# A change to a kernel

A Trainium2 kernel in raw Bass. Each change is traced through the code before it is run; then its result is given, and at the end why.

## The inputs

From the reference program:

~~~python
kernel_name = 'mk_seq_postln_d2_jaxref_r8_4cc7a8'
~~~

The reference program's inputs, by name, type and shape:

~~~text
L0_attn_hidden_states: float32 [1, 2048, 128]
L0_attn_qkv_w: float32 [384, 128]
L0_attn_q_norm_w: float32 [128]
L0_attn_k_norm_w: float32 [128]
L0_attn_lr_proj_w: float32 [12, 128]
L0_attn_lr_proj_b: float32 [12]
L0_attn_w0: float32 [4, 64, 32]
L0_attn_w1: float32 [4, 32, 64]
L0_attn_w2: float32 [4, 64, 32]
L0_ffn_router_w: float32 [8, 128]
L0_ffn_W1: float32 [8, 128, 512]
L0_ffn_b1: float32 [8, 512]
L0_ffn_W2: float32 [8, 512, 128]
L0_ffn_b2: float32 [8, 128]
L1_attn_Wq: float32 [128, 1024]
L1_attn_Wk: float32 [128, 1024]
L1_attn_Wv: float32 [128, 1024]
L1_attn_Wo: float32 [1024, 128]
L1_attn_bo: float32 [128]
L1_ffn_router_DE: float32 [128, 8]
L1_ffn_w1_eDF: float32 [8, 128, 352]
L1_ffn_w3_eDF: float32 [8, 128, 352]
L1_ffn_w2_eFD: float32 [8, 352, 128]
L1_ffn_ws1_DF: float32 [128, 352]
L1_ffn_ws3_DF: float32 [128, 352]
L1_ffn_ws2_FD: float32 [352, 128]
~~~

## The kernel

This version passes the check below. Parts that the changes do not touch are left out, as marked.

~~~python
from contextlib import ExitStack
import numpy as np
import concourse.bass as bass
import concourse.mybir as mybir
F32 = mybir.dt.float32
F32R = mybir.dt.float32r
BF16 = mybir.dt.bfloat16
I32 = mybir.dt.int32
U32 = mybir.dt.uint32
ALU = mybir.AluOpType
ACT = mybir.ActivationFunctionType
# ... lines 12 to 17 stand in the diff
        self.counter, self.value, self.loop = counter, value, loop
    def back(self, n=1):
        t = Tick(self.counter, self.value, self.loop)
        t.value -= n * self.loop.per(self.counter)
        return t
class Loop:
    def __init__(self, book, name, n):
        self.book, self.name, self.n = book, name, n
        self.open = True
        self.start = {c: c.count for c in book.counters}
        self.index = None
    def per(self, counter):
        return self.book.known.get((self.name, counter.name), 0)
# ... lines 31 to 36 left out
class Counter:
    def __init__(self, book, name, step, credit=CREDIT):
        self.book, self.name, self.step = book, name, step
        self.sem = book.ctx.enter_context(book.nc.semaphore(name))
        self.count = credit
        book.counters.append(self)
        if credit:
            book.nc.sync.sem_inc(self.sem, credit)
    def mark(self, instruction):
        instruction.then_inc(self.sem, self.step)
        self.count += self.step
        return Tick(self, self.count, self.book.loop)
class Queue:
    def __init__(self, book, name, engine):
        self.book, self.name, self.engine = book, name, engine
        self.counter = Counter(book, f"done_{name}", 1)
        self.seen = {}
    def wait(self, *ticks):
        for t in ticks:
            if t is None:
                continue
            loop, value = t.loop, t.value
            if loop is not None and not loop.open:
                value += (loop.n - 1) * loop.per(t.counter)
                loop = None
            key = (t.counter, loop)
            if self.seen.get(key, -1) >= value:
                continue
            self.seen[key] = value
            if loop is None:
                self.engine.wait_ge(t.counter.sem, value)
            else:
                self.engine.wait_ge(t.counter.sem, loop.index * loop.per(t.counter) + value)
    def done(self, instruction):
        return self.counter.mark(instruction)
class Book:
    def __init__(self, nc, ctx, known):
        self.nc, self.ctx, self.known, self.found = nc, ctx, known, {}
        self.counters, self.loop, self.events = [], None, {}
        self.queues = [Queue(self, n, e) for n, e in (
            ("pe", nc.tensor), ("act", nc.scalar), ("dve", nc.vector), ("pool", nc.gpsimd), ("sp", nc.sync))]
        self.names = 0
    def dma(self, name, credit=CREDIT):
        return Counter(self, name, 16, credit)
    def run(self, name, n, body):
        loop = Loop(self, name, n)
        for q in self.queues:
            q.seen = {k: v for k, v in q.seen.items() if k[1] is None}
        with self.nc.Fori(0, n, 1) as i:
            loop.index, self.loop = i, loop
            self.events[name] = {}
            body(i)
        self.loop = None
        loop.close()
        for q in self.queues:
            q.seen = {k: v for k, v in q.seen.items() if k[1] is None}
def bcast(ap, shape):
    return ap.to_broadcast(list(shape))
class Net:
    def __init__(self, nc, ctx, known, io):
        self.nc, self.ctx, self.io = nc, ctx, io
        self.book = Book(nc, ctx, known)
        self.PE, self.A, self.V, self.G, self.S = self.book.queues
        self.psum = ctx.enter_context(nc.psum_tensor("psum", [P, 8, 512], F32))
        self.scratch = None
    def note(self, key, tick):
        book = self.book
        book.events[book.loop.name][key] = tick
        book.found[("event", book.loop.name, key)] = (tick.counter.name, tick.value - tick.loop.start[tick.counter])
    def prev(self, key):
        book, loop = self.book, self.book.loop
        if ("event", loop.name, key) not in book.known:
            return None
        name, offset = book.known[("event", loop.name, key)]
        counter = next(c for c in book.counters if c.name == name)
        return Tick(counter, loop.start[counter] + offset - loop.per(counter), loop)
    def settle(self, *queues):
        ticks = [Tick(q.counter, q.counter.count) for q in self.book.queues]
        for q in queues or self.book.queues:
# ... lines 116 to 121 stand in the diff
    n.ones = n.sb("ones", [P, P])
    n.blocks = n.sb("blocks", [P, P])
    n.mask4 = n.sb("mask4", [P, 4, 64])
    n.before = n.sb("before", [P, P])
    n.eps = n.sb("eps", [P, 4])
    ts = [G.done(nc.gpsimd.memset(t, v)) for t, v in (
        (n.ident[:, :], 0.0), (n.ones[:, :], 1.0), (n.blocks[:, :], 1.0), (n.mask4[:, :, :], 1.0),
        (n.before[:, :], 1.0), (n.eps[:, 0:1], 1e-6), (n.eps[:, 1:2], LN_EPS), (n.eps[:, 2:3], 1e-7),
        (n.eps[:, 3:4], 0.0))]
    G.wait(ts[-1])
    def keep(t, pattern, base, mult, op=ALU.is_ge, fill=0.0):
        k = G.done(nc.gpsimd.affine_select(out=t, in_=t, pattern=pattern, compare_op=op, fill=fill, base=base,
                                           channel_multiplier=mult))
        G.wait(k)
        return k
    keep(n.ident[:, :], [[-1, P]], 0, 1, ALU.not_equal, 1.0)
    b = n.blocks[:, :].rearrange("p (h x) -> p h x", h=4)
    keep(b, [[-32, 4], [0, 32]], 0, 1)
    keep(b, [[32, 4], [0, 32]], 31, -1)
    keep(n.mask4[:, :, :], [[-32, 4], [0, 64]], 0, 1)
    keep(n.mask4[:, :, :], [[32, 4], [0, 64]], 31, -1)
    keep(n.before[:, :], [[1, P]], -1, -1)
# ... lines 144 to 150 stand in the diff
        n.t_const = G.done(nc.gpsimd.tensor_copy(t[:, :], i32[:, :]))
HEADS, DH, HID, CHUNK = 4, 32, 64, 256
TPC = CHUNK // P
BASE_LR_INV = float(np.log(np.expm1(0.001)))
NS = ((4.0848, -6.8946, 2.927), (3.9505, -6.3029, 2.6377), (3.7418, -5.5913, 2.3037),
      (2.8769, -3.1427, 1.2046), (2.8366, -3.0525, 1.2012))
def ttt_attention(n, x_all, y_all, stats):
    nc, io, PE, A, V, G, S, ps = n.nc, n.io, n.PE, n.A, n.V, n.G, n.S, n.psum
    NT = x_all.shape[1]
    NC = NT // TPC
    with ExitStack() as mem:
        sb = lambda name, shape, dt=F32: n.sb("t_" + name, shape, dt, mem)
# ... lines 163 to 181 left out
        d_w = n.book.dma("ttt_weights")
        for dst, src in (
            (wraw[:, :, :], io["L0_attn_qkv_w"].rearrange("(a p) d -> p a d", p=P)),
            (lraw[:, :], io["L0_attn_lr_proj_w"]),
            (w02[:, 0], io["L0_attn_w0"].rearrange("h i d -> i h d")),
            (w02[:, 1], io["L0_attn_w2"].rearrange("h i d -> i h d")),
            (Wc[:, 2, :], io["L0_attn_w1"].rearrange("h o i -> (h o) i")),
# ... lines 189 to 191 left out
        ):
            t_w = d_w.mark(nc.sync.dma_start(dst, src))
        PE.wait(t_w, n.t_const)
# ... lines 195 to 205 left out
        for k, (a, _, _) in enumerate(NS):
            t_aI = V.done(nc.vector.tensor_scalar(aI[:, k, :], n.ident[:, :], a, None, ALU.mult))
        V.wait(t_w)
# ... lines 209 to 211 left out
        NR = sb("NR", [P, 129])
        Wn = sb("Wn", [P, 3, HID])
        def row_norms(w, t_in, out, t_free):
            A.wait(t_in, t_free)
            t_sq = A.done(nc.scalar.activation(sqw[:, :, :], w[:, :, :], ACT.Square))
            PE.wait(t_sq, n.t_b3)
            t_s = PE.done(nc.tensor.matmul(ps[:, 3, 0:2 * HID], n.blocks[:, :], sqw[:, 0:2, :], start=True, stop=True))
            V.wait(t_sq)
            t_r = V.done(nc.vector.tensor_reduce(rs[:, 0:1], sqw[:, 2, :], AX.X, ALU.add))
            A.wait(t_s, t_r)
            t1 = A.done(nc.scalar.activation(out[:, 0:2 * HID], ps[:, 3, 0:2 * HID], ACT.Sqrt))
            return A.done(nc.scalar.activation(out[:, 128:129], rs[:, 0:1], ACT.Sqrt)), t1
        def blocks_of(t_w, t_free):
            V.wait(t_w, t_free)
# ... lines 226 to 236 left out
        A.wait(t_w)
        t_N0, _ = row_norms(Wc, t_Wc, N0, None)
        t_WB, t_W1T = blocks_of(t_Wc, None)
        xs = sb("xs", [P, TPC, P])
        xT = sb("xT", [P, TPC * P])
# ... lines 242 to 251 left out
        d_x = n.book.dma("ttt_x")
        x_rows = io["L0_attn_hidden_states"].rearrange("b (t p) d -> p (b t) d", p=P)
        def project(c):
            S.wait(n.prev("x"))
            t_x = d_x.mark(nc.sync.dma_start(xs[:, :, :], x_rows[:, bass.ds(c * TPC, TPC), :]))
            PE.wait(t_x, n.prev("xT"))
# ... lines 258 to 260 left out
            A.wait(k, n.prev("xT_sb"))
            k = A.done(nc.scalar.activation(xT[:, :], ps[:, 0, 0:256], ACT.Copy))
            n.note("xT", k)
            PE.wait(k, n.prev("qk"), n.prev("v"), n.prev("lr"), t_wT)
# ... lines 265 to 271 left out
            A.wait(k, n.prev("sq2"))
            t_sq = A.done(nc.scalar.activation(sq[:, :, :].rearrange("p a b -> p (a b)"), qk, ACT.Square))
            V.wait(t_sq, n.prev("qkv_t"), n.prev("lrs"))
# ... lines 275 to 329 left out
            V.wait(t, n.prev("lrs"))
            lrc = ac[:, :]
            t_lr = V.done(nc.vector.scalar_tensor_tensor(w_[:, :], z[:, :], 0.0, lrc, ALU.max, ALU.add))
            A.wait(n.prev("qkv_t"), n.prev("lrs"))
# ... lines 334 to 337 left out
            for j, src, dst in ((0, qw[:, :, P:256], kl0), (2, qw[:, :, P:256], kl2), (1, vv[:, :, :], vl1)):
                t_g = G.done(nc.gpsimd.tensor_tensor(
# ... lines 340 to 343 left out
            PE.wait(t_qk, t_v, n.prev("tr"))
            for m in range(3):
                for t in range(TPC):
                    src = vv[:, t, :] if m == 2 else qw[:, t, m * P:(m + 1) * P]
                    at = (m * TPC + t) * P
# ... lines 349 to 358 left out
        sig, hb, sg, hd, dg, dh, v1, u = (sb(a, [P, 512]) for a in ("sig", "hb", "sg", "hd", "dg", "dh", "v1", "u"))
# ... lines 360 to 364 left out
        d_s = n.book.dma("ttt_stage")
# ... lines 366 to 372 left out
        def forward(c, b, t_free0, t_free1, t_free2):
# ... lines 374 to 384 left out
            t_h = V.done(nc.vector.tensor_tensor(hq[:, :], ps[:, 1, :], tq[:, :], ALU.mult))
            PE.wait(t_h, t_free2, b["W1T"])
# ... lines 387 to 395 left out
            for t in range(TPC):
                t_st = V.done(nc.vector.bn_stats(stats[:, bass.ds(c * TPC + t, 1), :].rearrange("p a s -> p (a s)"),
                                                 y_all[:, bass.ds(c * TPC + t, 1), :].rearrange("p a d -> p (a d)")))
            return t_h, k, t_st
        def update(c):
            PE.wait(n.prev("stage"), n.prev("hq"), n.prev("y"), n.prev("WB"))
# ... lines 402 to 413 left out
            t_sg = V.done(nc.vector.tensor_tensor(sg[:, :], ps[:, 0, :], sig[:, :], ALU.mult))
# ... lines 415 to 420 left out
            t_dg = V.done(nc.vector.tensor_tensor(dg[:, :], ps[:, 2, :], hb[:, :], ALU.mult))
# ... lines 422 to 426 left out
            t_h, t_o, t_st = forward(c, fb, t_sg, t_hb, t_dg)
            PE.wait(n.prev("X5"))
# ... lines 429 to 437 left out
            S.wait(t_gr)
# ... lines 439 to 492 left out
            t_Wn = V.done(nc.vector.tensor_tensor(Wn[:, :, :], ps[:, 4:7, 256:256 + HID], Wc[:, :, :], ALU.add))
            n.note("X5", t_Wn)
            t_r, _ = row_norms(Wn, t_Wn, NR, None)
# ... lines 496 to 514 left out
def row_stats(n, y_all, stats, t, eng_wait=True):
    n.V.wait(t)
    for i in range(y_all.shape[1]):
        t = n.V.done(n.nc.vector.bn_stats(stats[:, i, :], y_all[:, i, :]))
    return t
def layer_norm(n, y_all, stats, t_stats, out):
    nc, V, A = n.nc, n.V, n.A
    NT = y_all.shape[1]
# ... lines 523 to 535 left out
def transpose_all(n, x_all, xT, t_x, banks=(0, 1)):
    nc, PE, A = n.nc, n.PE, n.A
# ... lines 538 to 547 left out
def router(n, xT, rT, t_in, bank):
    nc, PE = n.nc, n.PE
    E = rT.shape[1]
    PE.wait(t_in)
    NT = xT.shape[1] // P
# ... lines 553 to 556 left out
    nc, V, G = n.nc, n.V, n.G
    NT, E = logits.shape[1:]
# ... lines 559 to 575 left out
    nc, V, A, PE = n.nc, n.V, n.A, n.PE
    NT, E = hot.shape[1:]
    ps = n.psum
# ... lines 579 to 637 left out
def dispatch(n, sb, hot, t_hot, tiles, bank, slots, experts):
    nc, V, PE = n.nc, n.V, n.PE
    NT, E = hot.shape[1:]
    ps = n.psum
    tot = sb("tot", [P, 2, NT + 1, E])
    cnt = sb("cnt", [P, E, NT])
    nt = sb("nt", [P, 2, E + 1])
    te = sb("te", [P, tiles, E])
    tef = sb("tef", [P, tiles])
    pos = sb("pos", [P, NT, E])
# ... lines 648 to 657 left out
    src, d = 0, 1
    while d < NT:
# ... lines 660 to 663 left out
        src, d = 1 - src, 2 * d
    V.wait(a)
    a = V.done(nc.vector.tensor_tensor(cnt[:, :, :], bcast(tot[:, src, NT, :].unsqueeze(2), [P, E, NT]),
                                       bcast(n.steps[:, :].unsqueeze(1), [P, E, NT]), ALU.is_gt))
    V.wait(a)
    V.done(nc.vector.memset(nt[:, :, 0:1], 0.0))
    a = V.done(nc.vector.tensor_reduce(nt[:, 0, 1:E + 1], cnt[:, :, :], AX.X, ALU.add))
    cur, d = 0, 1
    while d < E:
        V.wait(a)
        V.done(nc.vector.tensor_copy(nt[:, 1 - cur, 1:d + 1], nt[:, cur, 1:d + 1]))
        a = V.done(nc.vector.tensor_tensor(nt[:, 1 - cur, d + 1:E + 1], nt[:, cur, d + 1:E + 1], nt[:, cur, 1:E + 1 - d], ALU.add))
        cur, d = 1 - cur, 2 * d
    V.wait(a)
    a = V.done(nc.vector.tensor_tensor(te[:, :, :], bcast(nt[:, cur, 1:E + 1].unsqueeze(1), [P, tiles, E]),
                                       bcast(n.count[:, 0:tiles].unsqueeze(2), [P, tiles, E]), ALU.is_le))
    V.wait(a)
# ... lines 681 to 687 stand in the diff
    V.wait(a)
    a = V.done(nc.vector.tensor_tensor(pos[:, :, :], pos[:, :, :], hot[:, :, :], ALU.mult))
    V.wait(a)
    a = V.done(nc.vector.tensor_reduce(sl[:, :], pos[:, :, :], AX.X, ALU.add))
    V.wait(a)
    return V.done(nc.vector.tensor_copy(slots[:, :], sl[:, :])), t_te
def scatter(n, rows, x_all, slots, t_in, name):
    n.G.wait(*t_in)
    d = n.book.dma(name, 0)
# ... lines 697 to 708 stand in the diff
    FC = F // P
    NT = x_all.shape[1]
    cap = -(-NT * P * 5 // (4 * E))
    tiles = n.tiles
    with ExitStack() as mem:
        sb = lambda name, shape, dt=F32: n.sb("r_" + name, shape, dt, mem)
        W1 = sb("W1", [P, E * F])
# ... lines 716 to 812 stand in the diff
    nc, io, PE, A, V, G, S, ps = n.nc, n.io, n.PE, n.A, n.V, n.G, n.S, n.psum
    NT = x_all.shape[1]
    T = NT * P
    D = 64
    QT = 512
    NU = T // QT
    pairs = io["L1_attn_Wq"].shape[1] // (2 * D)
    scale = 1.0 / float(np.sqrt(D))
    POOL = 704
    SLOT = ((0, 1), (2, 3))
    B_O, B_P, B_M = 4, 5, 6
    with ExitStack() as mem:
        sb = lambda name, shape, dt=F32: n.sb("a_" + name, shape, dt, mem)
        xT = sb("xT", [P, T])
# ... lines 827 to 843 left out
        def get(key):
            if key in state:
                return state[key]
            if n.book.loop is not None:
                return n.prev(key)
            return n.book.events.get("heads", {}).get(key)
        def put(key, tick):
            state[key] = tick
            if n.book.loop is not None:
                n.note(key, tick)
        def load_qkv(pair, par):
            cols = slice(pair * P, (pair + 1) * P) if isinstance(pair, int) else bass.ds(pair * P, P)
            S.wait(get(f"Wq{par}"), get(f"Wk{par}"), get(f"Wv{par}"))
# ... lines 857 to 861 left out
        def load_o(pair, par):
            rows = slice(pair * P, (pair + 1) * P) if isinstance(pair, int) else bass.ds(pair * P, P)
            S.wait(get(f"Wo{par}"))
            put(f"do{par}", d_o[par].mark(nc.sync.dma_start(Wo[:, par, :], io["L1_attn_Wo"][rows, :])))
        def keys_job(par, qt, h):
            at = slice(qt * QT, (qt + 1) * QT)
            PE.wait(get(f"dq{par}"), get("B_P"))
            k = PE.done(nc.tensor.matmul(ps[:, B_P, :], Wk[:, par, h].rearrange("p a d -> p (a d)"), xT[:, at], start=True, stop=True))
            put(f"Wk{par}", k)
            A.wait(k, get(f"K{par}"))
            k = A.done(nc.scalar.activation(K1[:, par, h, at], ps[:, B_P, :], ACT.Copy))
            V.wait(k, get(f"K{par}"))
# ... lines 874 to 876 left out
        def values_job(par, qt):
            PE.wait(get(f"dq{par}"), get("B_P"))
# ... lines 879 to 882 left out
            A.wait(k, get(f"K{par}"))
# ... lines 884 to 886 left out
        def queries_job(par, u, qt, h):
            PE.wait(get(f"dq{par}"), get("B_P"))
            k = PE.done(nc.tensor.matmul(ps[:, B_P, :], Wq[:, par, h].rearrange("p a d -> p (a d)"), xT[:, qt * QT:(qt + 1) * QT], start=True, stop=True))
            put(f"Wq{par}", k)
            A.wait(k, get(f"M{u}"))
# ... lines 892 to 897 left out
        def max_job(par, u, k):
            h, qc, quarter, bank = k // 16, (k % 16) // 4, k % 4, B_M + k % 2
            PE.wait(get(f"Q{u}{h}"), get(f"Kready{par}{h}"), get(f"B{bank}"))
# ... lines 901 to 904 left out
        def max_row_job(u, h):
            V.wait(get(f"B{B_M}"), get(f"B{B_M + 1}"), get(f"nm{h}"))
            k = V.done(nc.vector.tensor_reduce(nm[:, h, :], mx[:, h, :, :], AX.X, ALU.max, negate=True))
            PE.wait(k, get("B_P"))
# ... lines 909 to 916 left out
        def scores(step, par, u, kc):
            b = SLOT[step % 2]
            PE.wait(get(f"slot{step % 2}"), get(f"M2ready{u}0"), get(f"M2ready{u}1"), get(f"Kready{par}1"))
            for h in range(2):
                at = slice(kc * P, (kc + 1) * P)
# ... lines 922 to 927 left out
            A.wait(k, get(f"pv{buf}"), get(f"addv{buf}"), get(f"addg{buf}"))
# ... lines 929 to 931 left out
        def weigh(step, par, u, kc):
            buf = step % 4
            PE.wait(get(f"exp{buf}"), get(f"Vready{par}"))
            if kc == 0:
                PE.wait(get("B_O"))
# ... lines 937 to 941 left out
            if kc == NT - 1:
                A.wait(k, get(f"Or{u}"))
# ... lines 944 to 948 left out
            for q, at, key, op in ((V, slice(POOL, 2 * QT), "addv", nc.vector.tensor_tensor),
                                   (G, slice(0, POOL), "addg", nc.gpsimd.tensor_tensor)):
                q.wait(get(f"exp{buf}"), get(f"{key}"), get(f"sums{u}") if kc == 1 else None)
# ... lines 952 to 957 left out
        def sums_job(u):
            PE.wait(get("addv"), get("addg"), get("B_P"))
# ... lines 960 to 963 left out
            V.wait(k, get("rr_free"))
# ... lines 965 to 967 left out
        def normalise_job(u):
            PE.wait(get("rr"), get("B_P"))
# ... lines 970 to 974 left out
            V.wait(k, get(f"Oraw{u}"), get("On_free"))
# ... lines 976 to 979 left out
        def output_job(par, qt):
            PE.wait(get("On"), get("B_P"), get(f"do{par}"))
# ... lines 982 to 987 left out
            V.wait(k, get(f"y{qt}"))
# ... lines 989 to 1013 left out
        STEPS = NT
        MAX_AT = [(kc, point) for kc in range(3, 14) for point in range(3)]
        def body(i, last):
            units = 2 * NU
            if last or True:
                pass
            for g in range(units):
                a, qt, u = g // NU, g % NU, g % 2
                more_q = not (last and g == units - 1)
                more_k = not (last and a == 1)
                ga, gq = ((g + 1) // NU) % 2, (g + 1) % NU
                pu, pqt, pa = 1 - u, (g - 1) % NU, ((g - 1) % units) // NU
                for kc in range(STEPS):
                    step = g * STEPS + kc
                    def maxima(point):
                        if more_q and (kc, point) in MAX_AT and MAX_AT.index((kc, point)) < 8 * NU:
                            max_job(ga, 1 - u, MAX_AT.index((kc, point)))
                    maxima(0)
                    if kc < STEPS - 1:
                        scores(step + 1, a, u, kc + 1)
                    elif more_q:
                        scores(step + 1, ga, 1 - u, 0)
                    if more_k and kc in (0, 1):
                        keys_job(1 - a, qt, kc)
                    if more_q and kc in (2, 3):
                        queries_job(ga, 1 - u, gq, kc - 2)
                    if more_k and kc == 4:
                        values_job(1 - a, qt)
                    if kc == 5:
                        sums_job(pu)
                    if kc == 7:
                        normalise_job(pu)
                    if kc == 8:
                        output_job(pa, pqt)
                    maxima(1)
                    if more_q and kc == 12:
                        max_row_job(1 - u, 0)
                    if more_q and kc == 14:
                        max_row_job(1 - u, 1)
                    weigh(step, a, u, kc)
                    maxima(2)
                if qt == NU - 1:
                    put(f"K{a}", get(f"Klast{a}"))
                    if not last:
                        load_qkv(2 * i + a + 2, a)
                if qt == 0:
                    if not (last and a == 1):
                        load_o(2 * i + a + 1, 1 - a)
        V.done(nc.vector.memset(acc[:, 1, :], 1.0))
        V.done(nc.vector.memset(Or[:, 1, :], 0.0))
        S.wait(ready["dq0"])
# ... lines 1065 to 1079 left out
def gated_experts(n, x_all, y_all, stats, t_x):
    nc, io, PE, A, V, G, S, ps = n.nc, n.io, n.PE, n.A, n.V, n.G, n.S, n.psum
    E, _, F = io["L1_ffn_w1_eDF"].shape
    FC = -(-F // P)
    FP, FL = FC * P, F - (FC - 1) * P
    NT = x_all.shape[1]
    tiles = n.tiles
    QT = 512
    with ExitStack() as mem:
        sb = lambda name, shape, dt=F32: n.sb("g_" + name, shape, dt, mem)
        w13 = sb("w13", [P, E, 2, F])
        w2 = sb("w2", [P, E * FC * P])
        w2v = w2[:, :].rearrange("p (e c d) -> p e c d", e=E, c=FC)
        ws13 = sb("ws13", [P, 2, FP])
# ... lines 1094 to 1116 stand in the diff
        with ExitStack() as tmp:
# ... lines 1118 to 1124 stand in the diff
            t = A.done(nc.scalar.activation(gate[:, :], mx[:, :], ACT.Sigmoid))
            G.wait(t)
            t_xg = G.done(nc.gpsimd.tensor_tensor(xg[:, :, :], x_all[:, :, :], bcast(gate[:, :].unsqueeze(2), [P, NT, P]), ALU.mult))
            t_slots, t_te = dispatch(n, tb, hot, t_hot, tiles, 3, slots, experts)
            n.settle()
        t_sc = scatter(n, n.x_rows[1], xg, slots, (t_slots, t_xg, n.t_zero), "gated_scatter")
        sg = sb("sg", [P, FC, QT])
        hh = sb("hh", [P, FC, QT])
        def shared(i):
            PE.wait(n.prev("t"), n.prev("h"))
            ks = []
            for m in range(2):
                for c in range(FC):
                    k = PE.done(nc.tensor.matmul(ps[:, 3 * m + c, :], ws13[:, m, c * P:(c + 1) * P], xT[:, bass.ds(i * QT, QT)], start=True, stop=True))
                    ks.append(k)
            for c in range(FC):
                A.wait(ks[c], n.prev("h"))
# ... lines 1142 to 1144 left out
                n.note("t", k)
                V.wait(k, ks[FC + c], n.prev("down"))
                k = V.done(nc.vector.tensor_tensor(hh[:, c, :], ps[:, 3 + c, :], sg[:, c, :], ALU.mult))
            n.note("h", k)
            PE.wait(k, n.prev("y"))
            for t in range(4):
                for c in range(FC):
                    k = nc.tensor.matmul(ps[:, 6, t * P:(t + 1) * P], hh[:, c, t * P:(t + 1) * P], ws2[:, c, :], start=(c == 0), stop=(c == FC - 1))
            k = PE.done(k)
            n.note("down", k)
            V.wait(k)
# ... lines 1156 to 1218 stand in the diff
    with ExitStack() as ctx:
# ... lines 1220 to 1234 stand in the diff
        d_z = n.book.dma("zero_rows")
# ... lines 1236 to 1242 stand in the diff
        n.V.wait(t_in)
        d = n.book.dma("dbg")
        def dump(name, src, t):
            if debug and name in debug:
                n.S.wait(t)
                n.S.wait(d.mark(nc.sync.dma_start(debug[name].rearrange("(t p) d -> p t d", p=P), src[:, :, :])))
        if start < 1:
            t = ttt_attention(n, x_all, y_all, stats)
            dump("y1", y_all, t)
            t_in = layer_norm(n, y_all, stats, t, x_all)
            dump("x1", x_all, t_in)
        n.settle()
        if start < 2:
            t = relu_experts(n, x_all, y_all, stats, t_in)
            t_in = layer_norm(n, y_all, stats, t, x_all)
            dump("x2", x_all, t_in)
        if start < 3:
            t = softmax_attention(n, x_all, y_all, stats, t_in)
            t_in = layer_norm(n, y_all, stats, t, x_all)
            dump("x3", x_all, t_in)
        t = gated_experts(n, x_all, y_all, stats, t_in)
        t_in = layer_norm(n, y_all, stats, t, x_all)
        n.S.wait(t_in, n.t_zero)
        n.S.wait(d.mark(nc.sync.dma_start(out.rearrange("b (t p) d -> p (b t) d", p=P), x_all[:, :, :])))
# ... lines 1267 to 1272 left out
def kernel(**inputs):
# ... lines 1274 to 1277 left out
    for _ in range(2):
        nc = _bacc.Bacc("TRN2", target_bir_lowering=False, num_devices=1)
        io = {name: nc.dram_tensor(f"in_{name}_dram", arrays[f"in_{name}_dram"].shape, F32, kind="ExternalInput").ap()
# ... lines 1281 to 1285 left out
~~~

## The check

Each version is built for the chip and then run in the instruction-level simulator with its race detector on. The run must end, and the outputs must be finite and agree with the reference within bounds. A version can fail by a data race, a semaphore race, a deadlock, NaN or inf, wrong values, a read of memory that it has not written, or a refusal by the build. The simulator fills memory that was never written with NaN and refuses most reads of bytes that still belong to an earlier tile.

## Change 1, to the kernel above

~~~diff
--- before.py
+++ after.py
@@ -12,6 +12,8 @@
 AX = mybir.AxisListType
 P = 128
 LN_EPS = 1e-5
+TILE = 256
+TP = TILE // P
 CREDIT = 1000
 class Tick:
     def __init__(self, counter, value, loop=None):
@@ -116,6 +118,28 @@
             q.wait(*ticks)
     def sb(self, name, shape, dt=F32, ctx=None):
         return (ctx or self.ctx).enter_context(self.nc.sbuf_tensor(name, shape, dt))
+class Carry:
+    def __init__(self, n, name):
+        self.n, self.name, self.now = n, name, {}
+    def get(self, key):
+        if key in self.now:
+            return self.now[key]
+        if self.n.book.loop is not None:
+            return self.n.prev(key)
+        return self.n.book.events.get(self.name, {}).get(key)
+    def put(self, key, tick):
+        self.now[key] = tick
+        if self.n.book.loop is not None:
+            self.n.note(key, tick)
+        return tick
+    def loop(self, count, body):
+        self.n.settle()
+        self.now = {}
+        def fresh(i):
+            self.now = {}
+            body(i)
+        self.n.book.run(self.name, count, fresh)
+        self.now = {}
 def constants(n):
     nc, G = n.nc, n.G
     n.ident = n.sb("ident", [P, P])
@@ -144,7 +168,7 @@
     n.e_less = n.sb("e_less", [P, 8])
     n.steps = n.sb("steps", [P, 16])
     n.count = n.sb("count", [P, 24])
-    for t, step, base in ((n.e_less, 1, -8), (n.steps, P, 0), (n.count, 1, 0)):
+    for t, step, base in ((n.e_less, 1, -8), (n.steps, TILE, 0), (n.count, 1, 0)):
         i32 = n.sb(f"i32_{base}_{step}", [P, t.shape[1]], I32)
         k = G.done(nc.gpsimd.iota(i32[:, :], pattern=[[step, t.shape[1]]], base=base, channel_multiplier=0))
         G.wait(k)
@@ -681,7 +705,7 @@
     a = V.done(nc.vector.tensor_reduce(tef[:, :], te[:, :, :], AX.X, ALU.add))
     V.wait(a)
     t_te = V.done(nc.vector.tensor_scalar(experts[:, :], tef[0:1, :], float(E - 1), None, ALU.min))
-    a = V.done(nc.vector.scalar_tensor_tensor(pos[:, :, :], bcast(nt[:, cur, 0:E].unsqueeze(1), [P, NT, E]), float(P),
+    a = V.done(nc.vector.scalar_tensor_tensor(pos[:, :, :], bcast(nt[:, cur, 0:E].unsqueeze(1), [P, NT, E]), float(TILE),
                                               tot[:, src, 0:NT, :], ALU.mult, ALU.add))
     V.wait(a)
     a = V.done(nc.vector.tensor_tensor(pos[:, :, :], within, pos[:, :, :], ALU.add))
@@ -697,12 +721,82 @@
     for i in range(x_all.shape[1]):
         t = d.mark(n.nc.gpsimd.indirect_dma_start(rows, bass.IndirectOffsetOnAxis(slots[:, i:i + 1], 0), x_all[:, i, :], None))
     return t
-def gather(n, rows, out, slots, t_in, name):
+def gather_add(n, rows, got, slots, t_in, name, base, y_all, stats):
     n.G.wait(*t_in)
     d = n.book.dma(name, 0)
-    for i in range(out.shape[1]):
-        t = d.mark(n.nc.gpsimd.indirect_dma_start(out[:, i, :], None, rows, bass.IndirectOffsetOnAxis(slots[:, i:i + 1], 0)))
+    NT = got.shape[1]
+    ticks = [d.mark(n.nc.gpsimd.indirect_dma_start(got[:, i, :], None, rows, bass.IndirectOffsetOnAxis(slots[:, i:i + 1], 0)))
+             for i in range(NT)]
+    for i in range(0, NT, 4):
+        n.V.wait(ticks[i + 3])
+        t = n.V.done(n.nc.vector.tensor_tensor(y_all[:, i:i + 4, :], base[:, i:i + 4, :], got[:, i:i + 4, :], ALU.add))
+        n.V.wait(t)
+        for k in range(4):
+            t = n.V.done(n.nc.vector.bn_stats(stats[:, i + k, :], y_all[:, i + k, :]))
     return t
+class Tiles:
+    def __init__(self, n, sb, name, x_rows, y_rows, bank_in, bank_out):
+        self.n, self.c = n, Carry(n, name)
+        self.x_rows, self.y_rows = (r.rearrange("(t p) d -> p t d", p=P) for r in (x_rows, y_rows))
+        self.xt, self.xT, self.yT, self.yt = (sb("tile_" + a, [P, 2, TILE]) for a in ("x", "xT", "yT", "y"))
+        self.bank_in, self.bank_out = bank_in, bank_out
+        self.d_x = [n.book.dma(f"{name}_x{u}") for u in range(2)]
+        self.d_y = [n.book.dma(f"{name}_y{u}") for u in range(2)]
+    def load(self, t, u):
+        n, c = self.n, self.c
+        n.S.wait(c.get(f"in{u}"))
+        c.put(f"x{u}", self.d_x[u].mark(n.nc.sync.dma_start(
+            self.xt[:, u, :].rearrange("p (a d) -> p a d", a=TP), self.x_rows[:, bass.ds(t * TP, TP), :])))
+    def turn_in(self, u):
+        n, c = self.n, self.c
+        n.PE.wait(c.get(f"x{u}"), c.get("in_free"))
+        for a in range(TP):
+            k = n.PE.done(n.nc.tensor.transpose(n.psum[:, self.bank_in, a * P:(a + 1) * P], self.xt[:, u, a * P:(a + 1) * P], n.ident[:, :]))
+        c.put(f"in{u}", k)
+        n.V.wait(k, c.get(f"up{u}"))
+        c.put(f"xT{u}", c.put("in_free", n.V.done(n.nc.vector.tensor_copy(self.xT[:, u, :], n.psum[:, self.bank_in, 0:TILE]))))
+    def turn_out(self, t, u):
+        n, c = self.n, self.c
+        n.PE.wait(c.get(f"yT{u}"), c.get("out_free"))
+        for a in range(TP):
+            k = n.PE.done(n.nc.tensor.transpose(n.psum[:, self.bank_out, TILE + a * P:TILE + (a + 1) * P], self.yT[:, u, a * P:(a + 1) * P],
+                                                n.ident[:, :]))
+        c.put(f"out{u}", k)
+        n.A.wait(k, c.get(f"st{u}"))
+        k = n.A.done(n.nc.scalar.activation(self.yt[:, u, :], n.psum[:, self.bank_out, TILE:2 * TILE], ACT.Copy))
+        c.put("out_free", k)
+        n.S.wait(k)
+        c.put(f"st{u}", self.d_y[u].mark(n.nc.sync.dma_start(
+            self.y_rows[:, bass.ds(t * TP, TP), :], self.yt[:, u, :].rearrange("p (a d) -> p a d", a=TP))))
+    def run(self, tiles, prepare, up, down):
+        def step(t, s, load=True, prep=True, out=True, dn=True):
+            if prep:
+                self.turn_in(1 - s)
+                prepare(t + 1, 1 - s)
+            if load:
+                self.load(t + 3, 1 - s)
+            up(s)
+            if out:
+                self.turn_out(t - 2, s)
+            if dn:
+                down(t - 1, 1 - s)
+        for u in range(2):
+            self.load(u, u)
+        self.turn_in(0)
+        prepare(0, 0)
+        self.load(2, 0)
+        step(0, 0, out=False, dn=False)
+        step(1, 1, out=False)
+        pairs = (tiles - 6) // 2
+        self.c.loop(pairs, lambda i: [step(2 * i + 2 + u, u) for u in range(2)])
+        for t in range(2 * pairs + 2, tiles + 2):
+            if t < tiles:
+                step(t, t % 2, t + 3 < tiles, t + 1 < tiles)
+            else:
+                self.turn_out(t - 2, t % 2)
+                if t == tiles:
+                    down(t - 1, 1 - t % 2)
+        return [self.c.get(f"st{u}") for u in range(2)]
 def relu_experts(n, x_all, y_all, stats, t_x):
     nc, io, PE, A, V, G, S, ps = n.nc, n.io, n.PE, n.A, n.V, n.G, n.S, n.psum
     E, _, F = io["L0_ffn_W1"].shape
@@ -716,97 +810,76 @@
         W2 = sb("W2", [P, E * FC * P])
         b1 = sb("b1", [P, E * FC])
         b1raw = sb("b1raw", [E, F])
-        b2 = sb("b2", [P, E * P])
+        b2 = sb("b2", [P, E])
+        b2raw = sb("b2raw", [E, P])
         rraw = sb("rraw", [E, P])
         rT = sb("rT", [P, E])
-        d_w = n.book.dma("relu_weights")
-        for dst, src in ((rraw[:, :], io["L0_ffn_router_w"]), (b1raw[:, :], io["L0_ffn_b1"]),
-                         (b2[:, :], io["L0_ffn_b2"].rearrange("(a e) d -> a (e d)", a=1).to_broadcast([P, E * P])),
-                         (W1[:, :].rearrange("p (e f) -> p e f", e=E), io["L0_ffn_W1"].rearrange("e p f -> p e f")),
+        d_s, d_w = n.book.dma("relu_small"), n.book.dma("relu_weights")
+        for dst, src in ((rraw[:, :], io["L0_ffn_router_w"]), (b1raw[:, :], io["L0_ffn_b1"]), (b2raw[:, :], io["L0_ffn_b2"])):
+            t_s = d_s.mark(nc.sync.dma_start(dst, src))
+        for dst, src in ((W1[:, :].rearrange("p (e f) -> p e f", e=E), io["L0_ffn_W1"].rearrange("e p f -> p e f")),
                          (W2[:, :].rearrange("p (g d) -> p g d", d=P), io["L0_ffn_W2"].rearrange("e (c p) d -> p (e c) d", p=P))):
             t_w = d_w.mark(nc.sync.dma_start(dst, src))
-        PE.wait(t_w)
+        PE.wait(t_s)
         nc.tensor.transpose(ps[:, 2, 0:E], rraw[:, :], n.ident[0:E, 0:E])
         for c in range(FC):
-            t = PE.done(nc.tensor.transpose(ps[:, 2, (c + 1) * E:(c + 2) * E], b1raw[:, c * P:(c + 1) * P], n.ident[0:E, 0:E]))
+            nc.tensor.transpose(ps[:, 2, (c + 1) * E:(c + 2) * E], b1raw[:, c * P:(c + 1) * P], n.ident[0:E, 0:E])
+        t = PE.done(nc.tensor.transpose(ps[:, 2, (FC + 1) * E:(FC + 2) * E], b2raw[:, :], n.ident[0:E, 0:E]))
         V.wait(t)
         t_rT = V.done(nc.vector.tensor_copy(rT[:, :], ps[:, 2, 0:E]))
         t_b1 = V.done(nc.vector.tensor_copy(b1[:, :].rearrange("p (e c) -> p c e", c=FC),
                                             ps[:, 2, E:E + FC * E].rearrange("p (c e) -> p c e", c=FC)))
+        t_b2 = V.done(nc.vector.tensor_copy(b2[:, :], ps[:, 2, (FC + 1) * E:(FC + 2) * E]))
         slots, experts = sb("slots", [P, NT], U32), sb("experts", [1, tiles], I32)
         with ExitStack() as tmp:
             tb = lambda name, shape, dt=F32: n.sb("rr_" + name, shape, dt, tmp)
             xT = tb("xT", [P, NT * P])
             t_xT = transpose_all(n, x_all, xT, t_x)
-            PE.wait(t_b1)
+            PE.wait(t_b2)
             t_lg, logits = router(n, xT, rT[:, :], t_xT, 2)
             mx, hot, t_mx, t_hot = top_one(n, tb, logits, t_lg)
             t_hot = capacity(n, tb, logits, mx, hot, t_mx, t_hot, cap)
             t_slots, t_te = dispatch(n, tb, hot, t_hot, tiles, 4, slots, experts)
             n.settle()
         t_sc = scatter(n, n.x_rows[0], x_all, slots, (t_slots, t_x, n.t_zero), "relu_scatter")
-        xt = sb("xt", [P, 2, P])
-        xT2 = sb("xT2", [P, 2, P])
-        W1s = sb("W1s", [P, 2, F])
-        b1s = sb("b1s", [P, 2, FC])
-        h = sb("h", [P, 2, F])
-        yt = sb("yt", [P, 2, P])
-        d_x = [n.book.dma(f"relu_x{u}") for u in range(2)]
-        d_y = [n.book.dma(f"relu_y{u}") for u in range(2)]
+        W1s, W2s, h = (sb(a, [P, 2, w]) for a, w in (("W1s", F), ("W2s", F), ("h", FC * TILE)))
+        bs = sb("bs", [P, 2, FC + 1])
+        tl = Tiles(n, sb, "relu_tiles", n.x_rows[0], n.y_rows[0], 4, 5)
+        get, put = tl.c.get, tl.c.put
         S.wait(t_sc)
-        for q in (PE, V):
-            q.wait(t_te, t_w, t_b1)
-        def pair(j):
-            t_ev, t_ws, t_h = [None] * 2, [None] * 2, [None] * 2
-            ev, ep = [None] * 2, [None] * 2
-            for u in range(2):
-                S.wait(n.prev(f"xt{u}"))
-                t_l = d_x[u].mark(nc.sync.dma_start(xt[:, u, :], n.x_rows[0][bass.ds((2 * j + u) * P, P), :]))
-                PE.wait(t_l, n.prev(f"xT{u}"))
-                k = PE.done(nc.tensor.transpose(ps[:, u, 0:P], xt[:, u, :], n.ident[:, :]))
-                n.note(f"xt{u}", k)
-                A.wait(k, n.prev(f"up{u}"))
-                t_ev[u] = A.done(nc.scalar.activation(xT2[:, u, :], ps[:, u, 0:P], ACT.Copy))
-                n.note(f"xT{u}", t_ev[u])
-                ev[u] = nc.vector.value_load(experts[0:1, bass.ds(2 * j + u, 1)], min_val=0, max_val=E - 1)
-                ep[u] = nc.tensor.value_load(experts[0:1, bass.ds(2 * j + u, 1)], min_val=0, max_val=E - 1)
-                V.wait(n.prev(f"up{u}"))
-                V.done(nc.vector.tensor_copy(W1s[:, u, :], W1[:, bass.ds(ev[u] * F, F)]))
-                V.wait(n.prev(f"h{u}"))
-                t_ws[u] = V.done(nc.vector.tensor_copy(b1s[:, u, :], b1[:, bass.ds(ev[u] * FC, FC)]))
-            for u in range(2):
-                PE.wait(t_ev[u], t_ws[u], n.prev(f"hb{u}"))
-                for c in range(FC):
-                    k = nc.tensor.matmul(ps[:, 2 + u, c * P:(c + 1) * P], W1s[:, u, c * P:(c + 1) * P], xT2[:, u, :], start=True, stop=True)
-                k = PE.done(k)
-                n.note(f"up{u}", k)
-                V.wait(k, t_ws[u], n.prev(f"dn{u}"))
-                k = V.done(nc.vector.tensor_tensor(h[:, u, :].rearrange("p (c t) -> p c t", c=FC),
-                                                   ps[:, 2 + u, :].rearrange("p (c t) -> p c t", c=FC),
-                                                   bcast(b1s[:, u, :].unsqueeze(2), [P, FC, P]), ALU.add))
-                n.note(f"hb{u}", k)
-                n.note(f"h{u}", k)
-                A.wait(k)
-                t_h[u] = A.done(nc.scalar.activation(h[:, u, :], h[:, u, :], ACT.Relu))
-            for u in range(2):
-                PE.wait(t_h[u], n.prev(f"y{u}"))
-                for c in range(FC):
-                    k = nc.tensor.matmul(ps[:, 4 + u, 0:P], h[:, u, c * P:(c + 1) * P],
-                                         W2[:, bass.ds(ep[u] * (FC * P) + c * P, P)], start=(c == 0), stop=(c == FC - 1))
-                k = PE.done(k)
-                n.note(f"dn{u}", k)
-                V.wait(k, n.prev(f"st{u}"))
-                k = V.done(nc.vector.tensor_tensor(yt[:, u, :], ps[:, 4 + u, 0:P], b2[:, bass.ds(ev[u] * P, P)], ALU.add))
-                n.note(f"y{u}", k)
-                S.wait(k)
-                n.note(f"st{u}", d_y[u].mark(nc.sync.dma_start(n.y_rows[0][bass.ds((2 * j + u) * P, P), :], yt[:, u, :])))
-        n.book.run("relu_tiles", tiles // 2, pair)
-        ev = n.book.events["relu_tiles"]
+        V.wait(t_w, t_te)
+        def prepare(t, u):
+            e = nc.vector.value_load(experts[0:1, bass.ds(t, 1)], min_val=0, max_val=E - 1)
+            V.wait(get(f"up{u}"))
+            put(f"W1{u}", V.done(nc.vector.tensor_copy(W1s[:, u, :], W1[:, bass.ds(e * F, F)])))
+            V.wait(get(f"h{u}"), get(f"yT{u}"))
+            V.done(nc.vector.tensor_copy(bs[:, u, 0:FC], b1[:, bass.ds(e * FC, FC)]))
+            put(f"bs{u}", V.done(nc.vector.tensor_copy(bs[:, u, FC:FC + 1], b2[:, bass.ds(e, 1)])))
+            V.wait(get(f"dn{u}"))
+            put(f"W2{u}", V.done(nc.vector.tensor_copy(W2s[:, u, :], W2[:, bass.ds(e * F, F)])))
+        def up(u):
+            PE.wait(get(f"xT{u}"), get(f"W1{u}"), get(f"h{u}"))
+            hp = ps[:, 2 * u:2 * u + 2, :].rearrange("p b t -> p (b t)")
+            for c in range(FC):
+                k = PE.done(nc.tensor.matmul(hp[:, c * TILE:(c + 1) * TILE], W1s[:, u, c * P:(c + 1) * P], tl.xT[:, u, :], start=True, stop=True))
+                if c % 2:
+                    A.wait(k, get(f"bs{u}"), get(f"dn{u}"))
+                    for b in (c - 1, c):
+                        r = A.done(nc.scalar.activation(h[:, u, b * TILE:(b + 1) * TILE], hp[:, b * TILE:(b + 1) * TILE], ACT.Relu,
+                                                        bias=bs[:, u, b:b + 1]))
+            put(f"up{u}", k)
+            put(f"h{u}", r)
+        def down(t, u):
+            PE.wait(get(f"h{u}"), get(f"W2{u}"), get(f"yT{1 - u}"), get("out_free"))
+            for c in range(FC):
+                k = nc.tensor.matmul(ps[:, 5, 0:TILE], W2s[:, u, c * P:(c + 1) * P], h[:, u, c * TILE:(c + 1) * TILE],
+                                     start=(c == 0), stop=(c == FC - 1))
+            put(f"dn{u}", PE.done(k))
+            A.wait(get(f"dn{u}"), get(f"out{u}"))
+            put(f"yT{u}", A.done(nc.scalar.activation(tl.yT[:, u, :], ps[:, 5, 0:TILE], ACT.Identity, bias=bs[:, u, FC:FC + 1])))
+        t_st = tl.run(tiles, prepare, up, down)
         got = sb("got", [P, NT, P])
-        t_g = gather(n, n.y_rows[0], got, slots, (ev["st0"], ev["st1"]), "relu_gather")
-        V.wait(t_g)
-        t = V.done(nc.vector.tensor_tensor(y_all[:, :, :], x_all[:, :, :], got[:, :, :], ALU.add))
-        t = row_stats(n, y_all, stats, t)
+        t = gather_add(n, n.y_rows[0], got, slots, t_st, "relu_gather", x_all, y_all, stats)
         n.settle()
         return t
 def softmax_attention(n, x_all, y_all, stats, t_x):
@@ -1094,23 +1167,25 @@
         ws2 = sb("ws2", [P, FC, P])
         rT = sb("rT", [P, E])
         w13s = sb("w13s", [P, 2, 2, FP])
+        w2s = sb("w2s", [P, 2, FP])
         lo = FL // 32 * 32
         for part in (w2v[lo:P, :, FC - 1, :], ws2[lo:P, FC - 1, :], ws13[:, :, F:FP], w13s[:, :, :, F:FP]):
             t_pad = V.done(nc.vector.memset(part, 0.0))
-        d_w = n.book.dma("gated_weights")
+        d_w = [n.book.dma(f"gated_weights{i}") for i in range(3)]
         S.wait(t_pad)
         full = (FC - 1) * P
-        for dst, src in (
-            (rT[:, :], io["L1_ffn_router_DE"]),
-            (ws13[:, 0, 0:F], io["L1_ffn_ws1_DF"]), (ws13[:, 1, 0:F], io["L1_ffn_ws3_DF"]),
-            (ws2[:, 0:FC - 1, :], io["L1_ffn_ws2_FD"][0:full, :].rearrange("(c p) d -> p c d", p=P)),
-            (ws2[0:FL, FC - 1, :], io["L1_ffn_ws2_FD"][full:F, :]),
-            (w13[:, :, 0, :], io["L1_ffn_w1_eDF"].rearrange("e p f -> p e f")),
-            (w13[:, :, 1, :], io["L1_ffn_w3_eDF"].rearrange("e p f -> p e f")),
-            (w2v[0:FL, :, FC - 1, :], io["L1_ffn_w2_eFD"][:, full:F, :].rearrange("e p d -> p e d")),
-            *((w2v[:, :, c, :], io["L1_ffn_w2_eFD"][:, c * P:(c + 1) * P, :].rearrange("e p d -> p e d")) for c in range(FC - 1)),
+        t_w = [None] * 3
+        for part, dst, src in (
+            (0, rT[:, :], io["L1_ffn_router_DE"]),
+            (1, ws13[:, 0, 0:F], io["L1_ffn_ws1_DF"]), (1, ws13[:, 1, 0:F], io["L1_ffn_ws3_DF"]),
+            (1, ws2[:, 0:FC - 1, :], io["L1_ffn_ws2_FD"][0:full, :].rearrange("(c p) d -> p c d", p=P)),
+            (1, ws2[0:FL, FC - 1, :], io["L1_ffn_ws2_FD"][full:F, :]),
+            (2, w13[:, :, 0, :], io["L1_ffn_w1_eDF"].rearrange("e p f -> p e f")),
+            (2, w13[:, :, 1, :], io["L1_ffn_w3_eDF"].rearrange("e p f -> p e f")),
+            (2, w2v[0:FL, :, FC - 1, :], io["L1_ffn_w2_eFD"][:, full:F, :].rearrange("e p d -> p e d")),
+            *((2, w2v[:, :, c, :], io["L1_ffn_w2_eFD"][:, c * P:(c + 1) * P, :].rearrange("e p d -> p e d")) for c in range(FC - 1)),
         ):
-            t_w = d_w.mark(nc.sync.dma_start(dst, src))
+            t_w[part] = d_w[part].mark(nc.sync.dma_start(dst, src))
         slots, experts = sb("slots", [P, NT], U32), sb("experts", [1, tiles], I32)
         xT = sb("xT", [P, NT * P])
         xg = sb("xg", [P, NT, P])
@@ -1118,7 +1193,7 @@
             tb = lambda name, shape, dt=F32: n.sb("gr_" + name, shape, dt, tmp)
             gate = tb("gate", [P, NT])
             t_xT = transpose_all(n, x_all, xT, t_x)
-            PE.wait(t_w)
+            PE.wait(t_w[0])
             t_lg, logits = router(n, xT, rT[:, :], t_xT, 2)
             mx, hot, t_mx, t_hot = top_one(n, tb, logits, t_lg)
             A.wait(t_mx)
@@ -1156,63 +1231,45 @@
             at = bass.ds(i * 4, 4)
             n.note("y", V.done(nc.vector.tensor_tensor(y_all[:, at, :], ps[:, 6, :].rearrange("p (a d) -> p a d", a=4),
                                                        x_all[:, at, :], ALU.add)))
-        PE.wait(t_w)
+        PE.wait(t_w[1])
         n.book.run("shared", NT * P // QT, shared)
-        xt = sb("xt", [P, 2, P])
-        xT2 = sb("xT2", [P, 2, P])
-        sig = sb("sig", [P, 2, FP])
-        h = sb("h", [P, 2, FP])
-        yt = sb("yt", [P, 2, P])
-        d_x = [n.book.dma(f"gated_x{u}") for u in range(2)]
-        d_y = [n.book.dma(f"gated_y{u}") for u in range(2)]
+        sig = sb("sig", [P, FC * TILE])
+        h = sb("h", [P, 2, FC * TILE])
+        n.settle()
+        tl = Tiles(n, sb, "gated_tiles", n.x_rows[1], n.y_rows[1], 6, 7)
+        get, put = tl.c.get, tl.c.put
         S.wait(t_sc)
-        n.settle()
-        def pair(j):
-            t_ev, t_ws, t_h, ep = ([None] * 2 for _ in range(4))
-            for u in range(2):
-                S.wait(n.prev(f"xt{u}"))
-                t_l = d_x[u].mark(nc.sync.dma_start(xt[:, u, :], n.x_rows[1][bass.ds((2 * j + u) * P, P), :]))
-                PE.wait(t_l, n.prev(f"y{u}"))
-                k = PE.done(nc.tensor.transpose(ps[:, 6 + u, 0:P], xt[:, u, :], n.ident[:, :]))
-                n.note(f"xt{u}", k)
-                A.wait(k, n.prev(f"up{u}"))
-                t_ev[u] = A.done(nc.scalar.activation(xT2[:, u, :], ps[:, 6 + u, 0:P], ACT.Copy))
-                ev = nc.vector.value_load(experts[0:1, bass.ds(2 * j + u, 1)], min_val=0, max_val=E - 1)
-                ep[u] = nc.tensor.value_load(experts[0:1, bass.ds(2 * j + u, 1)], min_val=0, max_val=E - 1)
-                V.wait(n.prev(f"up{u}"))
-                t_ws[u] = V.done(nc.vector.tensor_copy(w13s[:, u, :, 0:F], w13[:, bass.ds(ev, 1), :, :].rearrange("p a b f -> p (a b) f")))
-            for u in range(2):
-                PE.wait(t_ev[u], t_ws[u], n.prev(f"h{u}"))
-                for m in range(2):
-                    for c in range(FC):
-                        k = nc.tensor.matmul(ps[:, 2 + 2 * u + m, c * P:(c + 1) * P], w13s[:, u, m, c * P:(c + 1) * P], xT2[:, u, :], start=True, stop=True)
-                k = PE.done(k)
-                n.note(f"up{u}", k)
-                A.wait(k, n.prev(f"h{u}"))
-                k = A.done(nc.scalar.activation(sig[:, u, :], ps[:, 2 + 2 * u, 0:FP], ACT.Sigmoid))
-                V.wait(k)
-                k = V.done(nc.vector.tensor_tensor(sig[:, u, :], ps[:, 2 + 2 * u, 0:FP], sig[:, u, :], ALU.mult))
-                V.wait(k, n.prev(f"dn{u}"))
-                t_h[u] = V.done(nc.vector.tensor_tensor(h[:, u, :], ps[:, 3 + 2 * u, 0:FP], sig[:, u, :], ALU.mult))
-                n.note(f"h{u}", t_h[u])
-            for u in range(2):
-                PE.wait(t_h[u], t_ev[u])
-                for c in range(FC):
-                    k = nc.tensor.matmul(ps[:, 6 + u, P:2 * P], h[:, u, c * P:(c + 1) * P],
-                                         w2[:, bass.ds(ep[u] * (FC * P) + c * P, P)], start=(c == 0), stop=(c == FC - 1))
-                k = PE.done(k)
-                n.note(f"dn{u}", k)
-                A.wait(k, n.prev(f"st{u}"))
-                k = A.done(nc.scalar.activation(yt[:, u, :], ps[:, 6 + u, P:2 * P], ACT.Copy))
-                n.note(f"y{u}", k)
-                S.wait(k)
-                n.note(f"st{u}", d_y[u].mark(nc.sync.dma_start(n.y_rows[1][bass.ds((2 * j + u) * P, P), :], yt[:, u, :])))
-        n.book.run("gated_tiles", tiles // 2, pair)
-        ev = n.book.events["gated_tiles"]
-        t_g = gather(n, n.y_rows[1], xg, slots, (ev["st0"], ev["st1"], t_sc), "gated_gather")
-        V.wait(t_g)
-        t = V.done(nc.vector.tensor_tensor(y_all[:, :, :], y_all[:, :, :], xg[:, :, :], ALU.add))
-        t = row_stats(n, y_all, stats, t)
+        V.wait(t_w[2], t_te)
+        def prepare(t, u):
+            e = nc.vector.value_load(experts[0:1, bass.ds(t, 1)], min_val=0, max_val=E - 1)
+            V.wait(get(f"up{u}"))
+            put(f"w13{u}", V.done(nc.vector.tensor_copy(w13s[:, u, :, 0:F], w13[:, bass.ds(e, 1), :, :].rearrange("p a b f -> p (a b) f"))))
+            V.wait(get(f"dn{u}"))
+            put(f"w2{u}", V.done(nc.vector.tensor_copy(w2s[:, u, :], w2[:, bass.ds(e * FP, FP)])))
+        def up(u):
+            PE.wait(get(f"xT{u}"), get(f"w13{u}"), get("gated"))
+            hp = ps[:, 0:6, :].rearrange("p b t -> p (b t)")
+            at = [3 * u * 512 + b * TILE for b in range(6)]
+            ks = [PE.done(nc.tensor.matmul(hp[:, at[b]:at[b] + TILE], w13s[:, u, b // FC, (b % FC) * P:(b % FC + 1) * P], tl.xT[:, u, :],
+                                           start=True, stop=True)) for b in range(2 * FC)]
+            put(f"up{u}", ks[-1])
+            up1, up3 = hp[:, at[0]:at[0] + FC * TILE], hp[:, at[FC]:at[FC] + FC * TILE]
+            A.wait(ks[-1], get("gated"))
+            k = A.done(nc.scalar.activation(sig[:, :], up1, ACT.Sigmoid))
+            V.wait(k)
+            k = V.done(nc.vector.tensor_tensor(sig[:, :], up1, sig[:, :], ALU.mult))
+            V.wait(k, get(f"dn{u}"))
+            put("gated", put(f"h{u}", V.done(nc.vector.tensor_tensor(h[:, u, :], up3, sig[:, :], ALU.mult))))
+        def down(t, u):
+            PE.wait(get(f"h{u}"), get(f"w2{u}"), get(f"yT{1 - u}"), get("out_free"))
+            for c in range(FC):
+                k = nc.tensor.matmul(ps[:, 7, 0:TILE], w2s[:, u, c * P:(c + 1) * P], h[:, u, c * TILE:(c + 1) * TILE],
+                                     start=(c == 0), stop=(c == FC - 1))
+            put(f"dn{u}", PE.done(k))
+            A.wait(get(f"dn{u}"), get(f"out{u}"))
+            put(f"yT{u}", A.done(nc.scalar.activation(tl.yT[:, u, :], ps[:, 7, 0:TILE], ACT.Copy)))
+        t_st = tl.run(tiles, prepare, up, down)
+        t = gather_add(n, n.y_rows[1], xg, slots, (*t_st, t_sc), "gated_gather", y_all, y_all, stats)
         n.settle()
         return t
 def program(nc, known, io, out, debug=None, start=0):
@@ -1220,15 +1277,15 @@
         n = Net(nc, ctx, known, io)
         NT = io["L0_attn_hidden_states"].shape[1] // P
         E = io["L0_ffn_W1"].shape[0]
-        n.tiles = NT + E
+        n.tiles = NT * P // TILE + E
         constants(n)
         x_all = n.sb("x_all", [P, NT, P])
         y_all = n.sb("y_all", [P, NT, P])
         stats = n.sb("stats", [P, NT, 6])
         n.mv = n.sb("mv", [P, NT, 2])
         n.sd = n.sb("sd", [P, NT])
-        n.x_rows = [nc.dram_tensor(f"x_rows{i}", (n.tiles * P, P), F32, kind="Internal").ap() for i in range(2)]
-        n.y_rows = [nc.dram_tensor(f"y_rows{i}", (n.tiles * P, P), F32, kind="Internal").ap() for i in range(2)]
+        n.x_rows = [nc.dram_tensor(f"x_rows{i}", (n.tiles * TILE, P), F32, kind="Internal").ap() for i in range(2)]
+        n.y_rows = [nc.dram_tensor(f"y_rows{i}", (n.tiles * TILE, P), F32, kind="Internal").ap() for i in range(2)]
         n.G.wait(n.t_const)
         zero = n.sb("zero", [P, P])
         t = n.G.done(nc.gpsimd.memset(zero[:, :], 0.0))
@@ -1236,7 +1293,7 @@
         n.A.wait(t)
         for i in range(2):
             n.t_zero = d_z.mark(nc.scalar.dma_start(n.x_rows[i].rearrange("(t p) d -> p t d", p=P),
-                                                    bcast(zero[:, :].unsqueeze(1), [P, n.tiles, P])))
+                                                    bcast(zero[:, :].unsqueeze(1), [P, n.tiles * TP, P])))
         d_in = n.book.dma("x_in")
         src = io["L0_attn_hidden_states"] if not start else debug["x"]
         t_in = d_in.mark(nc.sync.dma_start(x_all[:, :, :], src.rearrange("b (t p) d -> p (b t) d", p=P)))
~~~

### Trace

1. Hunks in order.
- Constants `TILE = 256`, `TP = 2`.
- New class `Carry`: tick lookup by key, inside a loop and outside it.
- `n.steps` steps by 256, and the `pos` multiplier becomes 256.
- `gather` becomes `gather_add`: 16 indirect DMAs on one counter, with V waiting after every four.
- New class `Tiles`: buffers xt, xT, yT and yt, each `[P, 2, 256]`; counters `d_x[u]` and `d_y[u]`; one input bank and one output bank.
- `relu_experts`: `b2` is now `[P, E]` through a transpose, new `W2s` and `bs`, `h` is `[P, 2, FC*TILE]`, banks 0-3 for up, 4 in, 5 down/out.
- `gated_experts`: `w2s`, three weight semaphores, banks 0-5 for up, 6 in, 7 down/out.
- `program`: tile count and DRAM row counts.

2. Sizes. The old code filled `ps[:, 2 + u, :]` with FC*P columns, so FC = 4 and F = 512 in relu. `n.steps` has 16 columns and is broadcast over E to `[P, E, NT]`, so NT = 16. With E = 8, `n.tiles` = 2048/256 + 8 = 16. The sum of ceil(n_e/256) stays below 8 + 8, so it fits. `x_rows` holds 4096 rows, and the zeroing DMA covers `tiles*TP` = 32 groups of 128. The counts agree.

3. `b2` setup. The transpose of `b2raw` [8,128] writes bank 2 columns 40:48, and V copies them out. The router reuses bank 2 after `PE.wait(t_b2)`, V's last copy. `W1` and `W2` are read only after `V.wait(t_w, t_te)`. `b1` and `b2`, written by V, are covered by `n.settle()`.

4. Load semaphores. Can two loads on `d_x[u]` be in flight? `load` waits `in{u}`, and those transposes waited for `x{u}`, so only one is. At loop entry, `prev("x1")` is start + 16 - 16 = start, which is load(3,1), the tile turned in first. For slot 0 the value is load(4,0), used in the second half. `settle` skips DMA counters, but these waits cover them.

5. PSUM in relu. Up for u = 0 uses banks 0 and 1. ACT reads bank 0 after c = 1 while PE moves to bank 1. The next up(0) waits `h0`, the last ACT read. Bank 4: the transposes wait `in_free`. Bank 5: `turn_out(t-2, s)` waits `yT{s}`, the latest reader of columns 0:256, and `down` waits `out_free`. No two engines overlap in one bank.

6. Loop bounds: pairs = 5, so the loop runs t = 2..11 and the tail runs t = 12..17. t = 12 loads tile 15; t = 16 does turn_out(14,0) and down(15,1); t = 17 does turn_out(15,1). Every tile is covered once.

7. Are the weights in slot u still tile t-1's when `down(t - 1, 1 - s)` runs? In `step`, the order is `prepare(t + 1, 1 - s)`, load, `up(s)`, turn_out, then `down(t - 1, 1 - s)`. Tiles t+1 and t-1 share slot 1-s. Running it:
- Before the steps: prepare(0,0) puts W2 of expert(0) in `W2s[:, 0]`.
- Step 0: prepare(1,1) fills slot 1; up(0) makes h of tile 0.
- Step 1: prepare(2,0) runs first. `V.wait(get("dn0"))` gets None, because no down has been issued, and `W2s[:, 0]` is overwritten with W2 of expert(2). Then up(1). Then down(0,0) multiplies h of tile 0 by `W2s[:, 0]`, now expert(2)'s.

8. Is that a race or an ordered wrong read? `down` has `PE.wait(get(f"h{u}"), get(f"W2{u}"), ...)`, and `get("W20")` returns the newest tick, from prepare(2,0). PE is therefore forced to run after the overwrite. In step 3, prepare(4,0) waits `dn0` of tile 0, and down(2,0) then uses expert(4). The accesses are ordered and the operand is wrong on every schedule.

9. The loop repeats this. Middle trip t = 6: prepare(7,1) waits dn of tile 3, and down(5,1) uses expert(7). In the tail at t = 14, prepare(15,1) precedes down(13,1). From t = 15 nothing is prepared, so only tiles 14 and 15 keep their own weights.

10. `bs` column FC meets the same fate. prepare(2,0) waits `h0` and an absent `yT0`, then writes b2 of expert(2); ACT's yT for tile 0 reads it. The order holds through the W2 tick and dn, so this too is deterministic. Columns 0:FC are safe, because up(t-1) has read them and `h` was waited for.

11. Does the wrong expert matter? Experts are numbered in tile order. With 2048 tokens over 8 experts, two tiles apart is usually another expert unless one expert holds three tiles. Most tokens would get another expert's second matrix. The results stay finite.

12. Gated phase: `w2s` follows the same pattern with the same error. PSUM: u = 0 uses banks 0-2, u = 1 banks 3-5, with ACT and V reads ordered by ks[-1], k and "gated". The padding of `w13s` F:FP is still zeroed, and `w2s` copies all FP columns of a padded `w2`.

13. `gather_add`: 16 gathers share one counter, and V waits at 64, 128 and so on while later gathers run. The Trainium skill's page on DMA says a wait for 16·(k+1) can pass early when later DMAs fill the count. This is a real hazard on silicon. Whether the detector reports it for gathers on one Pool queue is not shown by the printed lines. The split of the gated weights over three semaphores avoids the same pattern there.

14. Space: relu gains about 4 KiB for W2s, 4 for h and 5 for tile buffers, and loses about 4 for b2. Growth is small. `bias=bs[:, u, b:b + 1]` is a legal [P,1] operand.

15. Weighing: the overwritten `W2s` and `bs` are certain on every schedule and corrupt both expert layers. The partial waits in `gather_add` are a possible semaphore race that depends on how the detector treats queued gathers. No deadlock or build fault was found. The forecast is finite but wrong outputs, with a semaphore race as the second possibility.

Verdict before the run: it gives wrong values (chance of passing: 3 in 100).

### Result

The version failed with a semaphore race.

~~~text
SemaphoreRace: DVE (I-2687) waits for semaphore $118 relu_gather >= 64, which can be met by Pool (I-2640) (incremented it to 16), Pool (I-2643) (incremented it to 32), Pool (I-2646) (incremented it to 48), Pool (I-2649) (incremented it to 64) and also by Pool (I-2676) (incremented it to 208), Pool (I-2679) (incremented it to 224), Pool (I-2682) (incremented it to 240), Pool (I-2685) (incremented it to 256): on hardware the wait may pass after either.
~~~

## Trying a fix

Step 13: in `gather_add`, DVE's wait for `relu_gather` >= 64 counts Pool's increments to 16 through 64, but those to 208 through 256 can also meet it. Each group of four needs its own counter. Steps 7 to 10 also hold: `prepare` must follow `down`.

~~~diff
--- before.py
+++ after.py
@@ -724,7 +724,7 @@
 def gather_add(n, rows, got, slots, t_in, name, base, y_all, stats):
     n.G.wait(*t_in)
-    d = n.book.dma(name, 0)
     NT = got.shape[1]
-    ticks = [d.mark(n.nc.gpsimd.indirect_dma_start(got[:, i, :], None, rows, bass.IndirectOffsetOnAxis(slots[:, i:i + 1], 0)))
+    d = [n.book.dma(f"{name}{g}", 0) for g in range(NT // 4)]
+    ticks = [d[i // 4].mark(n.nc.gpsimd.indirect_dma_start(got[:, i, :], None, rows, bass.IndirectOffsetOnAxis(slots[:, i:i + 1], 0)))
              for i in range(NT)]
     for i in range(0, NT, 4):
@@ -773,5 +773,4 @@
             if prep:
                 self.turn_in(1 - s)
-                prepare(t + 1, 1 - s)
             if load:
                 self.load(t + 3, 1 - s)
@@ -781,4 +780,6 @@
             if dn:
                 down(t - 1, 1 - s)
+            if prep:
+                prepare(t + 1, 1 - s)
         for u in range(2):
             self.load(u, u)
~~~

Each wait for 64 now needs all four increments on its counter, and no other gather touches it. The two calls add six semaphores. With `prepare` after `down`, the `dn` and `yT` waits cover tile t-1 before its slot is refilled, and every wait still names earlier work, so no deadlock is expected. A fault hidden in the gated phase or in left-out code is the remaining risk. Chance of passing: 85 in 100.

The patched version passed the check.

The pass confirms that separate counters per group of four clear the reported race. It does not show that the moved `prepare` was needed, as no run tested that hunk alone; the patched version was not run on a chip. The patch cures both faults by the code and keeps DVE's wait after every four gathers, now for the whole count of that group's counter. It gives up issuing the weight copies for tile t+1 ahead of `up(s)` and `down(t - 1, 1 - s)`.

## Why change 1 failed

The deciding rule is in the Trainium skill's DMA page: a wait on a semaphore shared by DMAs in flight proves an earlier DMA has landed only if later ones cannot supply the count. The earlier `gather` also shared one counter, but returned only the last tick, and a wait for the whole 256 needs every increment.

The second fault, found by reading, has its own rule: a staging slot may be refilled only after its last reader has been issued and is ordered ahead of the refill, here by a wait. Before the change, relu's matmul read `W2[:, bass.ds(ep[u] * (FC * P) + c * P, P)]` directly, so no staged copy could be replaced. With `prepare` after `down`, `get(f"dn{u}")` names tile t-1's read, as does `get(f"yT{u}")` for relu's `bs`.

A chip would be exposed to the race too: the page says engines finish independently and reports stale partitions on trn2 when DMAs in flight shared a semaphore. The `tensor_tensor` could read `got` before its rows land. This kernel on a chip: not run.

The trace in hindsight. Step 13 found the exact lines and the right rule, then discounted them: "Whether the detector reports it for gathers on one Pool queue is not shown by the printed lines." It had granted the hazard on silicon and doubted only whether the check would report it. The DMA page gives a common queue no order of completions, and the check lists a semaphore race as a failure of its own.

Step 15 then ranked the race as merely possible, although the missing order is in the program on every schedule. The wait on `relu_gather` is also reached before the final outputs can be compared, so wrong values could not be met first.

Steps 7 to 10 and 12 describe a second fault that the code supports. Its wrong values were never compared: the race came first in the failing version, and the patched version mends both at once. The pass therefore agrees with those steps without proving them. The counts of 16 gathers and of waits at 64 and 128 hold.

To carry over. When one wait on the last of several DMAs sharing a semaphore is split into waits on partial counts, check that each later increment of that semaphore is ordered after the wait, or after the increments that the wait counts. A common issuing queue does not order their completions.
